# Audio tower kernel: weight staging moved into the expert-weight buffer, earlier release of two PSUM banks, and start-up and table-fill work reordered across engines

A Trainium2 kernel in raw Bass, reviewed for correctness before it was run.

## The reference

~~~python
import numpy as np
import jax
import jax.numpy as jnp
def _softmax(x, axis=-1):
    return jax.nn.softmax(x, axis=axis)
def _gelu(x):
    return jax.nn.gelu(x, approximate=True)
def _silu(x):
    return jax.nn.silu(x)
def _sigmoid(x):
    return jax.nn.sigmoid(x)
def _layernorm(x, axis=-1, eps=1e-05):
    m = jnp.mean(x, axis=axis, keepdims=True)
    v = jnp.var(x, axis=axis, keepdims=True)
    return (x - m) / jnp.sqrt(v + eps)
def _scatter_add(tgt, idx, src, axis=0):
    return tgt.at[idx].add(src)
def _segment_sum(src, seg, n):
    return jax.ops.segment_sum(src, seg, n)
kernel_name = 'mk_audio_tower_d1_tok_audfeat512_r4_4d97aa'
def setup_inputs(seed: int=0):
    np.random.seed(seed)
    _w = jnp.asarray
    def _rec_inputs():
        import jax
        import jax.numpy as jnp
        _rk = jax.random.key(seed)
        x = -0.00190633 + 1.00279 * jax.random.normal(jax.random.fold_in(_rk, 1), (16, 750, 7), jnp.float32)
        return x
    x = _rec_inputs()
    def _L0_tok_setup():
        import jax, jax.numpy as jnp
        import numpy as np
        SIG_DEPTH = 4
        def _outer(a, b):
            return (a[:, :, None] * b[:, None, :]).reshape(a.shape[0], -1)
        key = jax.random.key(seed)
        k1, k2 = jax.random.split(key)
        B, L, Cin = (64, 64, 7)
        out_dim = 128
        C = Cin + 1
        sig_channels = sum((C ** k for k in range(1, SIG_DEPTH + 1)))
        inp = jax.random.normal(k1, (B, L, Cin), dtype=jnp.float32)
        W = jax.random.normal(k2, (out_dim, sig_channels), dtype=jnp.float32) * 0.02
        b = jnp.zeros((out_dim,), dtype=jnp.float32)
        return {'inp': inp, 'W': W, 'b': b}
    _L0_tok_all = _L0_tok_setup()
    _L0_tok_in = {k: v for k, v in _L0_tok_all.items() if k in ('W', 'b')}
    del _L0_tok_all
    def _L0_attn_setup():
        import jax, jax.numpy as jnp
        import numpy as np
        B, N_CTX, D_MODEL = (2, 1024, 128)
        key = jax.random.key(seed)
        kx, kw = jax.random.split(key)
        x = jax.random.normal(kx, (B, N_CTX, D_MODEL), dtype=jnp.float32)
        W = jax.random.normal(kw, (D_MODEL, D_MODEL), dtype=jnp.float32) * 0.02
        return {'x': x, 'W': W}
    _L0_attn_all = _L0_attn_setup()
    _L0_attn_in = {k: v for k, v in _L0_attn_all.items() if k in ('W',)}
    del _L0_attn_all
    def _L0_ffn_setup():
        import jax, jax.numpy as jnp
        import numpy as np
        from jax import lax
        N_EXPERTS = 16
        TOP_K = 2
        D_MODEL = 128
        D_FF = 512
        key = jax.random.key(seed)
        ks = jax.random.split(key, 7)
        s_in = 1.0 / np.sqrt(D_MODEL)
        s_ff = 1.0 / np.sqrt(D_FF)
        x = jax.random.normal(ks[0], (2, 512, D_MODEL), dtype=jnp.float32)
        router_w = jax.random.uniform(ks[1], (N_EXPERTS, D_MODEL), jnp.float32, -s_in, s_in)
        router_b = jax.random.uniform(ks[2], (N_EXPERTS,), jnp.float32, -s_in, s_in)
        w1 = jax.random.uniform(ks[3], (N_EXPERTS, D_FF, D_MODEL), jnp.float32, -s_in, s_in)
        b1 = jax.random.uniform(ks[4], (N_EXPERTS, D_FF), jnp.float32, -s_in, s_in)
        w2 = jax.random.uniform(ks[5], (N_EXPERTS, D_MODEL, D_FF), jnp.float32, -s_ff, s_ff)
        b2 = jax.random.uniform(ks[6], (N_EXPERTS, D_MODEL), jnp.float32, -s_ff, s_ff)
        return {'x': x, 'router_w': router_w, 'router_b': router_b, 'w1': w1, 'b1': b1, 'w2': w2, 'b2': b2}
    _L0_ffn_all = _L0_ffn_setup()
    _L0_ffn_in = {k: v for k, v in _L0_ffn_all.items() if k in ('router_w', 'router_b', 'w1', 'b1', 'w2', 'b2')}
    del _L0_ffn_all
    return {'x': x, 'L0_tok_W': _L0_tok_in['W'], 'L0_tok_b': _L0_tok_in['b'], 'L0_attn_W': _L0_attn_in['W'], 'L0_ffn_router_w': _L0_ffn_in['router_w'], 'L0_ffn_router_b': _L0_ffn_in['router_b'], 'L0_ffn_w1': _L0_ffn_in['w1'], 'L0_ffn_b1': _L0_ffn_in['b1'], 'L0_ffn_w2': _L0_ffn_in['w2'], 'L0_ffn_b2': _L0_ffn_in['b2']}
def reference(x, L0_tok_W, L0_tok_b, L0_attn_W, L0_ffn_router_w, L0_ffn_router_b, L0_ffn_w1, L0_ffn_b1, L0_ffn_w2, L0_ffn_b2):
    import jax
    import jax.numpy as jnp
    def _L0_tok_ref(inp, W, b):
        import jax, jax.numpy as jnp
        import numpy as np
        SIG_DEPTH = 4
        def _outer(a, b):
            return (a[:, :, None] * b[:, None, :]).reshape(a.shape[0], -1)
        B, L, Cin = inp.shape
        t = jnp.broadcast_to(jnp.linspace(0.0, 1.0, L, dtype=inp.dtype)[None, :, None], (B, L, 1))
        x = jnp.concatenate([t, inp], axis=-1)
        C = Cin + 1
        d = SIG_DEPTH
        dx = jnp.transpose(x[:, 1:] - x[:, :-1], (1, 0, 2))
        init = tuple((jnp.zeros((B, C ** (k + 1)), x.dtype) for k in range(d)))
        def step(levels, v):
            e = [v]
            for k in range(1, d):
                e.append(_outer(e[-1], v) / (k + 1))
            new = []
            for k in range(d):
                acc = levels[k] + e[k]
                for i in range(k):
                    acc = acc + _outer(levels[i], e[k - 1 - i])
                new.append(acc)
            sig = jnp.concatenate(new, axis=-1)
            return (tuple(new), sig)
        _, sigs = jax.lax.scan(step, init, dx)
        sigs = jnp.transpose(sigs, (1, 0, 2))
        return sigs @ W.T + b
    def _L0_attn_ref(x, W):
        import jax, jax.numpy as jnp
        import numpy as np
        B, N_CTX, D_MODEL = (2, 1024, 128)
        n_ctx = x.shape[-2]
        K = jnp.einsum('bnd,ed->bne', x, W)
        causal = jnp.tril(jnp.ones((n_ctx, n_ctx), dtype=bool))
        mask = jnp.where(causal, 0.0, -jnp.inf).astype(x.dtype)
        scores = jnp.einsum('bqd,bkd->bqk', x, K) + mask
        attn = jax.nn.softmax(scores, axis=-1)
        return x + jnp.einsum('bqk,bkd->bqd', attn, K)
    def _L0_ffn_ref(x, router_w, router_b, w1, b1, w2, b2):
        import jax, jax.numpy as jnp
        import numpy as np
        from jax import lax
        N_EXPERTS = 16
        TOP_K = 2
        D_MODEL = 128
        D_FF = 512
        B, S, D = x.shape
        xt = x.reshape(-1, D)
        logits = xt @ router_w.T + router_b
        probs = jax.nn.softmax(logits, axis=-1)
        topk_p, topk_i = lax.top_k(probs, TOP_K)
        onehot = jax.nn.one_hot(topk_i, N_EXPERTS, dtype=probs.dtype)
        gates = jnp.sum(onehot * topk_p[..., None], axis=1)
        def expert_step(acc, packed):
            w1e, b1e, w2e, b2e, ge = packed
            h = jax.nn.gelu(xt @ w1e.T + b1e, approximate=False)
            y = h @ w2e.T + b2e
            return (acc + y * ge[:, None], None)
        out, _ = lax.scan(expert_step, jnp.zeros_like(xt), (w1, b1, w2, b2, gates.T))
        return out.reshape(B, S, D)
    h = _L0_tok_ref(x, L0_tok_W, L0_tok_b)
    h = h + _L0_attn_ref(_layernorm(h, axis=-1), L0_attn_W)
    h = h + _L0_ffn_ref(_layernorm(h, axis=-1), L0_ffn_router_w, L0_ffn_router_b, L0_ffn_w1, L0_ffn_b1, L0_ffn_w2, L0_ffn_b2)
    return h
_drawn_inputs = setup_inputs
def setup_inputs(seed=0):
    import zlib
    import numpy as np
    out = dict(_drawn_inputs(seed))
    spreads = {'L0_tok_b': (0.0, 2.0)}
    factors = {'L0_attn_W': 28.224,
     'L0_ffn_router_w': 8.0,
     'L0_ffn_router_b': 28.837,
     'L0_ffn_w1': 8.0,
     'L0_ffn_b1': 60.585,
     'L0_ffn_w2': 8.0,
     'L0_ffn_b2': 200.0}
    for name, (base, spread) in spreads.items():
        noise = np.random.default_rng([zlib.crc32(name.encode()), seed]).standard_normal(out[name].shape)
        drawn = base * np.exp(spread * noise) if base else spread * noise
        out[name] = jnp.asarray(drawn.astype(out[name].dtype))
    for name, factor in factors.items():
        out[name] = (out[name] * factor).astype(out[name].dtype)
    return out
~~~

## The kernel before

This version passed the check below.

Parts that the change does not touch are left out, as marked.

~~~python
from contextlib import ExitStack
import concourse.bass as bass
from concourse import mybir
F32 = mybir.dt.float32
F32R = mybir.dt.float32r
BF16 = mybir.dt.bfloat16
U32 = mybir.dt.uint32
ALU = mybir.AluOpType
ACT = mybir.ActivationFunctionType
AX = mybir.AxisListType
P = 128
B = 16
STEPS = 749
T = 6
LAST = STEPS - (T - 1) * P
C = 8
D = 128
E = 16
FF = 512
LH = 4
EPS = 1e-5
MASKED = -1e30
SLOT = 256
REGION = 12288
SLOTS = 110
SLOTX = SLOTS + 2
RING = 4
ROW = D + 4
DUMMY = E * REGION
SPILL = DUMMY + SLOT
OUT_ROWS = B * STEPS
assert (2 * OUT_ROWS + E * (SLOT - 1)) // SLOT <= SLOTS and OUT_ROWS + SLOT <= REGION
MAGIC = float(0x5F3759DF)
GROUPS = [[0, 1, 2], [3], [4], [5]]
PLACE = {0: 0, 2: P, 1: 4 * P, 3: 0, 4: 0, 5: 0}
# ... lines 36 to 47 left out
def build(nc, xa, xb, x0, w4, w3x, w3y, tok_b, attn_w, router_w, router_b, w1, b1, w2, b2, out):
    ctx = ExitStack()
    with ctx:
        def sb(name, shape, dt=F32):
            return ctx.enter_context(nc.sbuf_tensor(name, shape, dt))
        def sem(name):
            return ctx.enter_context(nc.semaphore(name))
        BT = B * T
# ... lines 56 to 138 left out
        slot_i = sb("slot_i", [P, 2, SLOTX], mybir.dt.int32)
        seen_i = sb("seen_i", [P, RING, SLOTX], mybir.dt.int32)
        fillrow = sb("fillrow", [P, E], mybir.dt.int32)
        xg = sb("xg", [P, 4, 2 * ROW])
        gate = sb("gate", [P, 2, 2])
        gtmp = sb("gtmp", [P, 2, 2, 2])
        destu = sb("destu", [P, RING, 2], U32)
        b1c = sb("b1c", [P, 2, 4])
        yr = sb("yr", [P, RING, 2 * D])
        zero1 = sb("zero1", [P, 2])
        sorted_x = nc.dram_tensor("sorted_x", [SPILL + B * SLOT, ROW], F32).ap()
        first_count = nc.dram_tensor("first_count", [1, RING], F32).ap()
        w1c = [inc3[:, 0, :], inc3[:, 1, :]]
        xTc = [loc3[:, 0, 0:SLOT], loc3[:, 1, 0:SLOT]]
        wstage_ctx = ExitStack()
        wstage = wstage_ctx.enter_context(nc.sbuf_tensor("wstage", [P, 2, 1024], F32))
        w4h = wstage_ctx.enter_context(nc.sbuf_tensor("w4h", [P, 6, 1024], F32R))
        w4l = wstage_ctx.enter_context(nc.sbuf_tensor("w4l", [P, 6, 1024], F32R))
        wstage_ctx.close()
        w2_all = sb("w2_all", [P, E * (FF // P), D])
        b2_all = sb("b2_all", [P, E * D])
        hTc = sb("hTc", [P, 2, 4, SLOT])
        psP = ctx.enter_context(nc.psum_tensor("psP", [P, 2, 512], F32))
        psA = ctx.enter_context(nc.psum_tensor("psA", [P, 2, 512], F32))
        psS = ctx.enter_context(nc.psum_tensor("psS", [P, 512], F32))
        psO = ctx.enter_context(nc.psum_tensor("psO", [P, 512], F32))
        psW = ctx.enter_context(nc.psum_tensor("psW", [P, 1024], F32))
        psH = [psP[:].rearrange("p a b -> p (a b)"), psA[:].rearrange("p a b -> p (a b)")]
        psX, psY = psS, [psO[:, 0:2 * D], psW[:, 0:2 * D]]
        ld = sem("loaded_small")
        ldw = [sem("loaded_w_a"), sem("loaded_w_b")]
        w_split = sem("w_split")
        w_hi = sem("w_hi")
        consts = sem("consts")
        pchain = sem("pool_chain")
        paths = sem("paths")
        inc2_ready, run2_ready, s2_sum = sem("inc2_ready"), sem("run2_ready"), sem("s2_sum")
        a2_ready = sem("a2_ready")
        inc3_ready, loc3_ready = sem("inc3_ready"), sem("loc3_ready")
        a3_sum, a3_hi, a3_lo = sem("a3_sum"), sem("a3_hi"), sem("a3_lo")
        pack_sum, pack_copied = sem("pack_sum"), sem("pack_copied")
        main_done, weighed, dy_ready = sem("main_done"), sem("weighed"), sem("dy_ready")
        path_sum, h_ready = sem("path_sum"), sem("h_ready")
        ch_pre, ch_run2, ch_setup = sem("ch_pre"), sem("ch_run2"), sem("ch_setup")
# ... lines 183 to 186 left out
        x1_scale, x1_upper, x2_scale, x2_upper = sem("x1_scale"), sem("x1_upper"), sem("x2_scale"), sem("x2_upper")
        ch_ln1, ch_ln2, ch_att = sem("ch_ln1"), sem("ch_ln2"), sem("ch_att")
        x2_ready, x2T_psum, x2T_ready, logits = sem("x2_ready"), sem("x2T_psum"), sem("x2T_ready"), sem("logits")
        lg_ready, pr_ready, gates_ready = sem("lg_ready"), sem("pr_ready"), sem("gates_ready")
        ch_fin = sem("ch_fin")
        h_stored = sem("h_stored")
        mask_ready, rank_psum, pos_ready, xrow_ready, scattered = (
            sem("mask_ready"), sem("rank_psum"), sem("pos_ready"), sem("xrow_ready"), sem("scattered"))
        spill_ready = sem("spill_ready")
        ch_pos = sem("ch_pos")
        counts, tiles_ready, tiles_sum, ind_ready, slot_sum, table = (
            sem("counts"), sem("tiles_ready"), sem("tiles_sum"), sem("ind_ready"), sem("slot_sum"), sem("table"))
        ch_tab = sem("ch_tab")
        filled = sem("filled")
        wl, wl2 = sem("w1_loaded"), sem("w2_loaded")
        xg_in = [sem(f"xg_in{k}") for k in range(4)]
        xT_psum, xT_ready, w1_ready, up, gelu, down = (
            sem("xT_psum"), sem("xT_ready"), sem("w1_ready"), sem("up"), sem("gelu_done"), sem("down"))
        meta_ready, y_ready, y_seen = sem("meta_ready"), sem("y_ready"), sem("y_seen")
        added = [sem(f"added{k}") for k in range(RING)]
        ch_y, ch_meta = sem("ch_y"), sem("ch_meta")
        st = sem("stored")
        rows_seen = sem("rows_seen")
        st1_done, st2_done = sem("st1_done"), sem("st2_done")
        v_cur_ready, ch_a2 = sem("v_cur_ready"), sem("ch_a2")
        block = ctx.enter_context(nc.Block())
        N_LN = 7 + 9
        N_PRE = 2
        N_FIN = 17
        N_POS = 10
        N_PC = 10
        N_CONST = 24 + 1
        @block.sync
        def _(sp):
            sp.dma_start(xas[:], xa).then_inc(ld, 16)
            sp.dma_start(xbs[:], xb).then_inc(ld, 16)
# ... lines 223 to 225 left out
            sp.dma_start(rb[:], router_b.broadcast_to([P, E])).then_inc(ld, 16)
            sp.dma_start(b1_all_e[:], b1.rearrange("e p c -> p e c")).then_inc(wl, 16)
            sp.wait_ge(pchain, N_PC)
            sp.dma_start(bias0[0:1, :], tok_b).then_inc(ld, 16)
            srcs = [w4[k * P:(k + 1) * P, :] for k in range(4)] + [w3x, w3y]
            for k, src in enumerate(srcs):
                if k >= 2:
                    sp.wait_ge(w_split, k - 1)
                sp.dma_start(wstage[:, k % 2, :], src).then_inc(ldw[k % 2], 16)
            sp.dma_start(w1_all[:], w1.rearrange("e p f -> p e f")).then_inc(wl, 16)
            sp.wait_ge(consts, N_CONST)
            sp.dma_start(out[OUT_ROWS:, :], fill[:, :, 0:D]).then_inc(st, 16)
            sp.dma_start(sorted_x[DUMMY:DUMMY + SLOT, :].rearrange("(p s) c -> p s c", s=2), fill[:]).then_inc(st, 16)
            def store(f):
                sp.wait_ge(attended, 4 * (f + 1))
                n = (T - 1) * P
                sp.dma_start(out[bass.ds(f * STEPS, n), :].rearrange("(t p) d -> p t d", p=P),
                             h1[:, 0:T - 1, :]).then_inc(h_stored, 16)
                sp.dma_start(out[bass.ds(f * STEPS + n, LAST), :], h1[0:LAST, T - 1, :]).then_inc(h_stored, 16)
            with sp.Fori(0, B) as f:
                store(f)
            sp.wait_ge(main_done, 2 * T * B)
            sp.wait_ge(w_split, 7)
            sp.dma_start(w2_all[:].rearrange("p (e c) d -> p e (c d)", e=E), w2.rearrange("e p c d -> p e (c d)")).then_inc(wl2, 16)
            sp.dma_start(b2_all[:], b2.rearrange("(a e) d -> a (e d)", a=1).broadcast_to([P, E * D])).then_inc(wl2, 16)
            sp.wait_ge(table, 1)
            for e in range(E):
                r = sp.value_load(fillrow[0:1, e:e + 1], min_val=0, max_val=DUMMY - SLOT)
                sp.dma_start(sorted_x[bass.ds(r, SLOT), :].rearrange("(p s) c -> p s c", s=2), fill[:])\
                    .then_inc(filled, 16)
            sp.wait_ge(filled, 16 * E)
            sp.wait_ge(scattered, 16 * 2 * T * B)
            sp.wait_ge(st, 32)
            sp.wait_ge(h_stored, 32 * B)
            def load_slot(j, k):
                after(sp, xT_psum, j - 3)
                after(sp, meta_ready, j - 3)
                r = sp.value_load(slot_i[0:1, 1, bass.ds(j, 1)] if not isinstance(j, int) else slot_i[0:1, 1, j:j + 1],
                                  min_val=0, max_val=DUMMY)
                sp.dma_start(xg[:, k, :], sorted_x[bass.ds(r, SLOT), :].rearrange("(p s) c -> p (s c)", s=2))\
                    .then_inc(xg_in[k], 16)
# ... lines 267 to 273 left out
            for k in range(RING):
                sp.wait_ge(added[k], 16 + 32 * len(range(k, SLOTS, RING)))
        @block.gpsimd
        def _(pool):
# ... lines 278 to 305 left out
            link(g.memset(fill[:], 0.0))
            g.memset(zero1[:, 0:2], 0.0).then_inc(consts, 1)
            g.memset(cnt[:, 0, :], 0.0).then_inc(consts, 1)
            link(g.memset(valid[:], 1.0))
# ... lines 310 to 316 left out
            link(g.memset(future[:], MASKED))
            g.affine_select(out=future[:], in_=future[:], compare_op=ALU.is_gt, fill=0.0, base=0,
                            pattern=[[1, P]], channel_multiplier=-1).then_inc(consts, 1)
            g.iota(iotai[:], [[0, T], [1, E]], base=0, channel_multiplier=0).then_inc(consts, 1)
            link.end()
            pool.wait_ge(consts, N_CONST - 1)
            g.tensor_copy(fill[:, :, D + 3], filli[:]).then_inc(consts, 1)
            pool.wait_ge(consts, N_CONST)
            pool.wait_ge(paths, 4)
            def run2_of(b):
                pool.wait_ge(inc2_ready, b + 1)
                after(pool, s2_sum, b)
                link = Link(pool, ch_run2, b * (T - 2), T - 2)
                for i in range(T - 1):
                    ins = g.tensor_tensor(run2[:, i + 1, :], run2[:, i, :], inc2[:, i, :], ALU.add)
# ... lines 332 to 335 left out
            def loc3_of(b, i, v):
                pool.wait_ge(a2_ready, b + 1)
                after(pool, a3_sum, 2 * T * b + 2 * i - 2)
                g.tensor_tensor(loc3[:, i % 2, :].rearrange("p (a c) -> p a c", c=C),
# ... lines 340 to 348 left out
            def scatter(f, i):
                for k in range(2):
                    g.indirect_dma_start(out=sorted_x, out_offset=bass.IndirectOffsetOnAxis(ap=posu[:, k, i:i + 1], axis=0),
                                         in_=xrow[:, i, :], in_offset=None).then_inc(scattered, 16)
            def rows_ready(f):
                pool.wait_ge(pos_ready, f + 1)
                pool.wait_ge(xrow_ready, f + 1)
                after(pool, rows_seen, f)
                g.tensor_tensor(zero1[:, 1:2], zero1[:, 0:1], zero1[:, 0:1], ALU.add).then_inc(rows_seen, 1)
            def body(b, tok, att, fin):
                if att:
# ... lines 360 to 385 left out
            def add_slot(j, k):
                cols = slice(j, j + 1) if isinstance(j, int) else bass.ds(j, 1)
                landed = [pool.value_load(seen_i[0:1, m, cols], min_val=16, max_val=16 + 32 * (SLOTS // RING + 1))
                          for m in range(RING)]
                pool.wait_ge(y_ready, j + 1)
                for m in range(RING):
                    pool.wait_ge(added[m], landed[m])
                after(pool, y_seen, j)
                g.tensor_tensor(zero1[:, 1:2], zero1[:, 0:1], zero1[:, 0:1], ALU.add).then_inc(y_seen, 1)
                for s in range(2):
                    g.indirect_dma_start(out=out, out_offset=bass.IndirectOffsetOnAxis(ap=destu[:, k, s:s + 1], axis=0),
                                         in_=yr[:, k, s * D:(s + 1) * D], in_offset=None,
                                         compute_op=ALU.add).then_inc(added[k], 16)
            pool.wait_ge(rows_seen, B)
            for k in range(RING):
                g.dma_start(first_count[:, k:k + 1], zero1[0:1, 0:1]).then_inc(added[k], 16)
            pool.wait_ge(table, 1)
            for j in range(SLOTS % RING):
                add_slot(j, j)
            with pool.Fori(0, SLOTS // RING) as n:
                for k in range(RING):
                    add_slot(n * RING + SLOTS % RING + k, (k + SLOTS) % RING)
        @block.scalar
        def _(act):
            a_ = nc.scalar
            for k in range(6):
                act.wait_ge(ldw[k % 2], 16 * (k // 2 + 1))
                a_.activation(w4h[:, k, :], wstage[:, k % 2, :], ACT.Copy).then_inc(w_hi, 1)
            act.wait_ge(consts, N_CONST)
            def hi_of(b, i):
                for h in range(2):
                    act.wait_ge(a3_sum, 2 * T * b + 2 * i + h + 1)
                    if h == 0:
                        after(act, main_done, 2 * T * b + 2 * i - 2)
                        if i > 0:
                            act.wait_ge(a3_lo, 2 * T * b + 2 * i)
                    for k in (2 * h, 2 * h + 1):
                        ins = a_.activation(a3h[:, i % 2, k * P:(k + 1) * P],
                                            psA[:, h, (k % 2) * 129:(k % 2) * 129 + P],
                                            ACT.Identity, bias=carry[:, i, k:k + 1])
                    ins.then_inc(a3_hi, 1)
            def packT_of(b, i):
                act.wait_ge(pack_sum, T * b + i + 1)
                a_.activation(packT[:, i % 2, :], psS[:, 0:256], ACT.Copy).then_inc(pack_copied, 1)
            def h_of(b, i):
                act.wait_ge(path_sum, T * b + i + 1)
                if i == 0:
                    after(act, h_saved, b)
                    after(act, x1_ready, b)
                    after(act, x1_upper, b)
                a_.activation(hb[:, i, :], psS[:, 0:P], ACT.Copy).then_inc(h_ready, 1)
            def upper_of(n, scaled, src, dst, nw, done):
                act.wait_ge(scaled, n + 1)
                for i in range(T // 2, T):
                    ins = a_.activation(dst[:, i, :], src[:, i, :], ACT.Identity, bias=nw[:, 5, i:i + 1],
                                        scale=nw[:, 3, i:i + 1])
                ins.then_inc(done, 1)
            def x1T_copy(a):
                act.wait_ge(x1T_psum, a + 1)
                a_.activation(x1T[:], psW[:, 0:T * P], ACT.Copy).then_inc(x1T_ready, 1)
            def k_copy(a):
                act.wait_ge(k_psum, a + 1)
                a_.activation(kT[:], psW[:, 0:T * P], ACT.Copy)
                a_.activation(kk[:, 4:6, :], psW[:, T * P:(T + 2) * P], ACT.Copy).then_inc(k_ready, 1)
            def exp_of(a, gi):
                act.wait_ge(negmax_ready, 4 * a + gi + 1)
                for q in GROUPS[gi]:
                    n = (q + 1) * P
# ... lines 454 to 456 left out
            def pT_copy(a, gi):
                n = max(PLACE[q] + (q + 1) * P for q in GROUPS[gi])
                act.wait_ge(pT_psum, 4 * a + gi + 1)
                a_.activation(probsT[:, 0:n], psW[:, 0:n], ACT.Copy).then_inc(pT_ready, 1)
            def x2T_copy(f):
                act.wait_ge(x2T_psum, f + 1)
                a_.activation(x2T[:], psW[:, 0:T * P], ACT.Copy).then_inc(x2T_ready, 1)
                after(act, scattered, 16 * 2 * T * f)
                act.wait_ge(x2_ready, f + 1)
                act.wait_ge(x2_upper, f + 1)
                a_.activation(xrow[:, :, 0:D], x2[:], ACT.Copy).then_inc(xrow_ready, 1)
            def router_exp(f):
                act.wait_ge(lg_ready, f + 1)
                a_.activation(pr[:], lg[:], ACT.Exp).then_inc(pr_ready, 1)
            def body(b, tok, att, fin):
                a, f = b - 1, b - 2
                if att:
                    h_of(a, T - 1)
                for i in range(T):
                    if tok and i + 1 < T:
                        hi_of(b, i + 1)
                        packT_of(b, i + 1)
                    if i == 1 and fin:
                        router_exp(f)
                    if tok and i >= 1:
                        h_of(b, i - 1)
                    if i == 0 and fin:
                        x2T_copy(f)
                    if att:
# ... lines 486 to 490 left out
                            exp_of(a, 0)
                        if i >= 2:
                            pT_copy(a, i - 2)
                            if i - 1 < 4:
                                exp_of(a, i - 1)
                if tok:
                    hi_of(b + 1, 0)
                    packT_of(b + 1, 0)
                if att:
                    upper_of(a, x2_scale, h1, x2, nw2, x2_upper)
            hi_of(0, 0)
            packT_of(0, 0)
            body(0, True, False, False)
            body(1, True, True, False)
            with act.Fori(2, B) as b:
                body(b, True, True, True)
            body(B, False, True, True)
            x2T_copy(B - 1)
            router_exp(B - 1)
            def xT_copy(j, u):
                act.wait_ge(xT_psum, j + 1)
                a_.activation(xTc[u], psX[:, 0:SLOT], ACT.Copy).then_inc(xT_ready, 1)
            def gelu_of(j, u):
                act.wait_ge(w1_ready, j + 1)
                for c in range(4):
                    if c % 2 == 0:
                        act.wait_ge(up, 2 * j + c // 2 + 1)
                    ins = a_.activation(hTc[:, u, c, :], psH[u][:, c * SLOT:(c + 1) * SLOT], ACT.Gelu,
                                        bias=b1c[:, u, c:c + 1])
                ins.then_inc(gelu, 1)
# ... lines 521 to 530 left out
        def _(dve):
# ... lines 532 to 534 left out
            link = Link(dve, ch_setup, 0, 8)
            d.tensor_tensor(v_all[:, 0:n0], xbs[:], xas[:], ALU.subtract).then_inc(paths, 1)
            x0b = x0s[:].rearrange("p (b c) -> p b c", c=C).unsqueeze(2).broadcast_to([P, B, T, C])
            link(d.tensor_tensor(xas[:].rearrange("p (b t c) -> p b t c", t=T, c=C),
# ... lines 539 to 547 left out
            link(d.tensor_copy(iota16[:], iotai[:]))
            d.tensor_copy(eoff[:], eoffi[:])
            d.tensor_copy(dest[:], desti[:])
            d.tensor_copy(iotaj[:], iotaji[:])
            link(d.tensor_copy(spill[:], spilli[:]))
            link(d.tensor_scalar(invalid[:], valid[:], -1.0, 1.0, ALU.mult, ALU.add))
            link(d.tensor_scalar(spill[:], spill[:], invalid[:], None, ALU.mult))
            link(d.tensor_scalar(invalid[:], invalid[:], float(SLOT), None, ALU.mult))
            link.end()
            for k in range(6):
                dve.wait_ge(w_hi, k + 1)
                d.tensor_tensor(w4l[:, k, :], wstage[:, k % 2, :], w4h[:, k, :].bitcast(F32),
                                ALU.subtract).then_inc(w_split, 1)
            dve.wait_ge(w_split, 6)
            d.tensor_copy(w4l[64:96, 5, :], w4h[64:96, 5, :].bitcast(F32)).then_inc(w_split, 1)
            def outer(out_, left, right, n, k):
                return d.tensor_tensor(out_, left.unsqueeze(n).broadcast_to(k),
                                       right.unsqueeze(n - 1).broadcast_to(k), ALU.mult)
            def inc2_of(b):
                cols = bass.ds(b * (T * C), T * C)
                flat = v_nxt[:].rearrange("p t c -> p (t c)")
                after(dve, loc3_ready, T * (b - 1) + 2)
                after(dve, s2_sum, b)
                link = Link(dve, ch_pre, b * N_PRE, N_PRE)
                link(d.tensor_scalar(flat, v_all[:, cols], 1.0, None, ALU.mult))
                k4 = [P, T, C, C]
                v4 = v_nxt[:].unsqueeze(2).broadcast_to(k4)
                for src, dst in ((a1_all, inc2), (b1_all, t1), (d1_all, t2)):
                    left = src[:, cols].rearrange("p (t c) -> p t c", c=C).unsqueeze(3).broadcast_to(k4)
                    ins = d.tensor_tensor(dst[:].rearrange("p t (i j) -> p t i j", j=C), left, v4, ALU.mult)
                    if dst is inc2:
                        ins.then_inc(inc2_ready, 1)
                link(ins)
                link.end()
            def a2_of(b):
                s2 = psS[:, 0:T * 64].rearrange("p (t n) -> p t n", n=64)
                dve.wait_ge(s2_sum, b + 1)
                after(dve, loc3_ready, T * b)
                after(dve, pack_sum, T * b)
                link = Link(dve, ch_a2, 3 * b, 3)
                cols = bass.ds(b * (T * C), T * C)
                a1v = a1_all[:, cols].rearrange("p (t c) -> p t c", c=C)
                link(d.tensor_scalar(pack[:, :, 192:200].bitcast(F32R), a1v, 1.0, None, ALU.mult))
                d.tensor_tensor(pack[:, :, 200:208], a1v, pack[:, :, 192:200], ALU.subtract)
                d.tensor_copy(pack[:, :, 224:232], pack[:, :, 192:200])
                d.scalar_tensor_tensor(c2[:], s2, 0.5, t2[:], ALU.mult, ALU.add)
                link(d.tensor_tensor(a2[:], s2, t1[:], ALU.add))
                link(d.tensor_copy(pack[:, :, 0:64].bitcast(F32R), a2[:]))
                d.tensor_tensor(pack[:, :, 64:128], a2[:], pack[:, :, 0:64], ALU.subtract)
                d.tensor_copy(pack[:, :, 128:192], pack[:, :, 0:64]).then_inc(a2_ready, 1)
                link.end()
            def inc3_of(b, i, v):
                after(dve, a3_sum, 2 * T * b + 2 * i - 2)
                d.tensor_tensor(inc3[:, i % 2, :].rearrange("p (a c) -> p a c", c=C),
                                a2[:, i, :].unsqueeze(2).broadcast_to([P, 64, C]),
                                v[:, i, :].unsqueeze(1).broadcast_to([P, 64, C]),
                                ALU.mult).then_inc(inc3_ready, 1)
# ... lines 605 to 615 left out
            def weigh(b, i, h):
# ... lines 617 to 629 left out
                if h == 1:
                    after(dve, path_sum, T * b + i - 1)
                    dve.wait_ge(weighed, n0 + 2 * LH)
                    d.tensor_tensor(dy[:, i % 2, :], dyp[:, 0, :], dyp[:, 1, :], ALU.add).then_inc(dy_ready, 1)
            def norm(link, stats, src, dst, rest, nw, scaled):
                for i in rest:
                    ins = d.bn_stats(stats[:, i, :], src[:, i, :])
# ... lines 637 to 665 left out
            def k_copy(a):
                dve.wait_ge(k_psum, a + 1)
                d.tensor_copy(kk[:, 0:4, :], psO[:].rearrange("p (k e) -> p k e", e=D)).then_inc(k_ready2, 1)
            def negmax_of(a, gi):
                dve.wait_ge(scores, 4 * a + gi + 1)
# ... lines 671 to 701 left out
            def router_logits(f):
# ... lines 703 to 707 left out
                d.tensor_tensor(lg[:], lg[:], r6[:, 0, :].unsqueeze(2).broadcast_to([P, T, E]),
                                ALU.subtract).then_inc(lg_ready, 1)
                return link
            def wide(x):
# ... lines 712 to 727 left out
            def choices(link):
                choose(link, 1)
                link(d.tensor_tensor(mask[:], sel[:, 1, :, :], sel[:, 2, :, :], ALU.add))
                d.tensor_scalar(mask[:, T - 1, :], mask[:, T - 1, :], valid[:], None, ALU.mult).then_inc(mask_ready, 1)
                link.end()
            def positions(f):
                link = Link(dve, ch_pos, f * N_POS, N_POS)
                dve.wait_ge(rank_psum, f + 1)
                d.tensor_reduce(cnt[:, 1, :], mask[:].rearrange("p t e -> p e t"), AX.X, ALU.add)
                link(d.tensor_tensor(tpos[:], psO[:, 0:T * E].rearrange("p (t e) -> p t e", e=E), eoff[:], ALU.add))
                for k in range(2):
                    link(d.tensor_tensor(sel[:, 0, :, :], sel[:, 1 + k, :, :], tpos[:], ALU.mult))
                    link(d.tensor_reduce(pos[:, k, :], sel[:, 0, :, :], AX.X, ALU.add))
                last = pos[:, :, T - 1]
                link(d.tensor_scalar(last, last, valid[:], None, ALU.mult))
                link(d.tensor_tensor(last, last, spill[:], ALU.add))
                after(dve, scattered, 16 * 2 * T * f)
                d.tensor_scalar(posu[:], pos[:], 1.0, None, ALU.mult)
                link(d.tensor_scalar(spill[:], spill[:], invalid[:], None, ALU.add))
# ... lines 747 to 751 left out
                link.end()
                d.tensor_copy(pos[:, 0, 0:1], pos[:, 0, 0:1]).then_inc(pos_ready, 1)
            def body(b, tok, att, fin):
                a, f = b - 1, b - 2
# ... lines 756 to 802 left out
                    ln2(a)
            inc2_of(0)
            a2_of(0)
            inc3_of(0, 0, v_nxt)
            inc3_of(0, 1, v_nxt)
            lo_of(0, 0)
            body(0, True, False, False)
            body(1, True, True, False)
            with dve.Fori(2, B) as b:
                body(b, True, True, True)
            body(B, False, True, True)
            last = router_logits(B - 1)
            router_probs(B - 1, last)
            choose(last, 0)
            choices(last)
            positions(B - 1)
            link = Link(dve, ch_tab, 0, 12)
            dve.wait_ge(counts, 1)
            link(d.tensor_scalar(tiles_i[0:E, :], psO[0:E, 0:1], 1.0 / SLOT, (SLOT - 1) / SLOT - 0.5 + 0.5 / SLOT,
                                 ALU.mult, ALU.add))
            d.tensor_copy(tiles_f[0:E, 0:1], tiles_i[0:E, :]).then_inc(tiles_ready, 1)
# ... lines 824 to 840 left out
            link.end()
            d.tensor_copy(slot_i[:, 0, :], slot_f[:, 0, :]).then_inc(table, 1)
            dve.wait_ge(table, 1)
            def w1_of(j, u, ex):
                after(dve, up, 2 * j - 2)
# ... lines 846 to 849 left out
            def meta_of(j, u, k, n):
                rows = xg[:, k, :].rearrange("p (s c) -> p s c", s=2)
                ev = slot_f[:, 0, j:j + 1] if isinstance(j, int) else slot_f[:, 0, bass.ds(j, 1)]
                if not isinstance(n, int) or n > 0:
                    dve.wait_ge(added[k], 16 + 32 * n)
                after(dve, y_ready, j - 1)
                link = Link(dve, ch_meta, j * 1, 1)
# ... lines 857 to 892 left out
        def _(pe):
# ... lines 894 to 903 left out
            def a3_of(b, i):
# ... lines 905 to 907 left out
                for k in range(4):
# ... lines 909 to 912 left out
                    if k % 2:
                        ins.then_inc(a3_sum, 1)
            def pack_of(b, i):
                pe.wait_ge(a2_ready, b + 1)
                after(pe, h_ready, T * b + (-1, 0, 0, 1, 2, 3)[i])
                after(pe, pack_copied, T * b + i)
                t_.transpose(psS[:, 0:P], pack[:, i, 0:P], ident[:])
                t_.transpose(psS[:, P:2 * P], pack[:, i, P:2 * P], ident[:]).then_inc(pack_sum, 1)
            def main_of(b, i, h):
                after(pe, weighed, LH * (2 * T * b + 2 * i + h - 1))
                if h == 0:
                    pe.wait_ge(a3_lo, 2 * T * b + 2 * i + 2)
                    pe.wait_ge(pack_copied, T * b + i + 1)
                o = psP[:, h, :]
                cols = slice(h * 512, h * 512 + 512)
                first = True
                for k in range(4):
                    hi, lo = (x[:, i % 2, k * P:(k + 1) * P] for x in (a3h, a3l))
                    for left, right in ((lo, w4h), (hi, w4l), (hi, w4h)):
                        t_.matmul(o, left, right[:, k, cols], start=first, stop=False)
                        first = False
                t_.matmul(o, packT[:, i % 2, P:2 * P], w4l[:, 5, cols], start=False, stop=False)
                t_.matmul(o, packT[:, i % 2, 0:P], w4h[:, 4, cols], start=False, stop=True)\
                    .then_inc(main_done, 1)
            def path_of(b, i):
                pe.wait_ge(dy_ready, T * b + i + 1)
                if i >= 1:
                    pe.wait_ge(h_ready, T * b + i)
                if i <= 3:
                    pe.wait_ge(pack_copied, T * b + i + 3)
                elif i == 4:
                    pe.wait_ge(a2_ready, b + 2)
                else:
                    pe.wait_ge(pack_copied, T * (b + 1) + 1)
                o = psS[:, 0:P]
                t_.matmul(o, upto[:], dy[:, i % 2, :], start=True, stop=False)
                left, right = (ones[:], bias0[:]) if i == 0 else (last_row[:], hb[:, i - 1, :])
                t_.matmul(o, left, right, start=False, stop=True).then_inc(path_sum, 1)
# ... lines 951 to 986 left out
                        ins = t_.transpose(psW[:, c:c + P], probs[:, c:c + P], ident[:])
                ins.then_inc(pT_psum, 1)
            def pv_of(a, gi):
                pe.wait_ge(pT_ready, 4 * a + gi + 1)
                if gi == 0:
                    pe.wait_ge(k_ready2, a + 1)
                    after(pe, pos_ready, a)
                else:
                    pe.wait_ge(attended, 4 * a + gi)
                for s, q in enumerate(GROUPS[gi]):
                    for k in range(q + 1):
                        c = PLACE[q] + k * P
                        ins = t_.matmul(psO[:, s * D:(s + 1) * D], probsT[:, c:c + P], kk[:, k, :],
                                        start=(k == 0), stop=(k == q))
                ins.then_inc(pv_psum, 1)
# ... lines 1002 to 1014 left out
            def rank_of(f):
                pe.wait_ge(mask_ready, f + 1)
                o = psO[:, 0:T * E]
                t_.matmul(o, before[:, 0:P], mask[:].rearrange("p t e -> p (t e)"), start=True, stop=False)
                for i in range(T - 1):
                    t_.matmul(psO[:, (i + 1) * E:T * E], ones[:],
                              mask[:, i, :].unsqueeze(1).broadcast_to([P, T - 1 - i, E]), start=False, stop=False)
                t_.matmul(o, ones[:], cnt[:, 0, :].unsqueeze(1).broadcast_to([P, T, E]), start=False, stop=True)\
                    .then_inc(rank_psum, 1)
            def body(b, tok, att, fin):
                a, f = b - 1, b - 2
                if att:
                    path_of(a, T - 1)
                for i in range(T):
                    if tok:
                        if i + 1 < T:
                            a3_of(b, i + 1)
                            pack_of(b, i + 1)
                        else:
                            s2_of(b + 1)
                        main_of(b, i, 0)
                        if i >= 1:
                            path_of(b, i - 1)
                    if fin and i == 0:
                        x2T_of(f)
                    if att:
# ... lines 1041 to 1046 left out
                    if tok:
                        main_of(b, i, 1)
                    if fin and i == 0:
                        logits_of(f)
                    if att:
                        if i == 0:
                            x1T_of(a)
                        if i >= 2:
                            pv_of(a, i - 2)
                        if 1 <= i < 5:
                            scores_of(a, i - 1)
                if tok:
                    a3_of(b + 1, 0)
                    pack_of(b + 1, 0)
            pe.wait_ge(ld, 16 * 7)
            s2_of(0)
            a3_of(0, 0)
            pack_of(0, 0)
            pe.wait_ge(w_split, 7)
            body(0, True, False, False)
            body(1, True, True, False)
            with pe.Fori(2, B) as b:
                body(b, True, True, True)
            body(B, False, True, True)
            x2T_of(B - 1)
            logits_of(B - 1)
            rank_of(B - 1)
            pe.wait_ge(pos_ready, B)
            t_.matmul(psS[:, 0:E], ones[:], cnt[:, 0, :], start=True, stop=True)
            t_.matmul(psO[0:E, 0:1], cnt[:, 0, :], ones[:, 0:1], start=True, stop=True).then_inc(counts, 1)
            pe.wait_ge(tiles_ready, 1)
            t_.matmul(psO[0:E, 16:17], upto[0:E, 0:E], tiles_f[0:E, 0:1], start=True, stop=True).then_inc(tiles_sum, 1)
            pe.wait_ge(ind_ready, 1)
            t_.matmul(psS[:, 0:2 * SLOTX], ones[0:E, :], ind[0:E, :, :].rearrange("p a j -> p (a j)"),
# ... lines 1081 to 1108 left out
            def slot(j, u, k1, n1):
                up_of(j, u)
                xT_of(j + 1, 1 - u, k1, n1)
                if not isinstance(j, int) or j > 0:
                    down_of(j - 1, 1 - u, expert_of(j - 1))
            pe.wait_ge(table, 1)
            pe.wait_ge(wl2, 32)
            xT_of(0, 0, 0, 0)
# ... lines 1117 to 1122 left out
def kernel(x, L0_tok_W, L0_tok_b, L0_attn_W, L0_ffn_router_w, L0_ffn_router_b, L0_ffn_w1, L0_ffn_b1,
# ... lines 1124 to 1136 left out
    W = np.asarray(L0_tok_W)
# ... lines 1138 to 1153 left out
    aps = {k: nc.dram_tensor(k, a.shape, mybir.dt.from_np(a.dtype), kind="ExternalInput").ap()
           for k, a in arrays.items()}
    out = nc.dram_tensor("out", (OUT_ROWS + SLOT, D), F32, kind="ExternalOutput").ap()
# ... lines 1157 to 1159 left out
~~~

## The change

The change shortens the start-up and several waits in the main loop. The token weights are staged in the still unused `w1_all` buffer, six stages at once, and split into high and low parts after the first batch's paths have been started, with the first matmuls waiting slice by slice. Two new semaphores, `s2_read` and `rank_read`, release `psS` and `psO` as soon as they have been read. The pack transposes go ahead of the level-3 matmuls, and the tail fill of the expert regions is shared between two DMA-issuing engines.

~~~diff
--- before.py
+++ after.py
@@ -147,15 +147,15 @@
         yr = sb("yr", [P, RING, 2 * D])
         zero1 = sb("zero1", [P, 2])
         sorted_x = nc.dram_tensor("sorted_x", [SPILL + B * SLOT, ROW], F32).ap()
         first_count = nc.dram_tensor("first_count", [1, RING], F32).ap()
+        wstage = [w1_all[:, 2 * k:2 * k + 2, :].rearrange("p e f -> p (e f)") for k in range(6)]
         w1c = [inc3[:, 0, :], inc3[:, 1, :]]
         xTc = [loc3[:, 0, 0:SLOT], loc3[:, 1, 0:SLOT]]
-        wstage_ctx = ExitStack()
-        wstage = wstage_ctx.enter_context(nc.sbuf_tensor("wstage", [P, 2, 1024], F32))
-        w4h = wstage_ctx.enter_context(nc.sbuf_tensor("w4h", [P, 6, 1024], F32R))
-        w4l = wstage_ctx.enter_context(nc.sbuf_tensor("w4l", [P, 6, 1024], F32R))
-        wstage_ctx.close()
+        split_ctx = ExitStack()
+        w4h = split_ctx.enter_context(nc.sbuf_tensor("w4h", [P, 6, 1024], F32R))
+        w4l = split_ctx.enter_context(nc.sbuf_tensor("w4l", [P, 6, 1024], F32R))
+        split_ctx.close()
         w2_all = sb("w2_all", [P, E * (FF // P), D])
         b2_all = sb("b2_all", [P, E * D])
         hTc = sb("hTc", [P, 2, 4, SLOT])
         psP = ctx.enter_context(nc.psum_tensor("psP", [P, 2, 512], F32))
@@ -165,16 +165,16 @@
         psW = ctx.enter_context(nc.psum_tensor("psW", [P, 1024], F32))
         psH = [psP[:].rearrange("p a b -> p (a b)"), psA[:].rearrange("p a b -> p (a b)")]
         psX, psY = psS, [psO[:, 0:2 * D], psW[:, 0:2 * D]]
         ld = sem("loaded_small")
-        ldw = [sem("loaded_w_a"), sem("loaded_w_b")]
+        ldw = [sem(f"loaded_w{k}") for k in range(6)]
         w_split = sem("w_split")
         w_hi = sem("w_hi")
         consts = sem("consts")
         pchain = sem("pool_chain")
         paths = sem("paths")
         inc2_ready, run2_ready, s2_sum = sem("inc2_ready"), sem("run2_ready"), sem("s2_sum")
-        a2_ready = sem("a2_ready")
+        a2_ready, s2_read = sem("a2_ready"), sem("s2_read")
         inc3_ready, loc3_ready = sem("inc3_ready"), sem("loc3_ready")
         a3_sum, a3_hi, a3_lo = sem("a3_sum"), sem("a3_hi"), sem("a3_lo")
         pack_sum, pack_copied = sem("pack_sum"), sem("pack_copied")
         main_done, weighed, dy_ready = sem("main_done"), sem("weighed"), sem("dy_ready")
@@ -189,10 +189,10 @@
         x2_ready, x2T_psum, x2T_ready, logits = sem("x2_ready"), sem("x2T_psum"), sem("x2T_ready"), sem("logits")
         lg_ready, pr_ready, gates_ready = sem("lg_ready"), sem("pr_ready"), sem("gates_ready")
         ch_fin = sem("ch_fin")
         h_stored = sem("h_stored")
-        mask_ready, rank_psum, pos_ready, xrow_ready, scattered = (
-            sem("mask_ready"), sem("rank_psum"), sem("pos_ready"), sem("xrow_ready"), sem("scattered"))
+        mask_ready, rank_psum, rank_read, pos_ready, xrow_ready, scattered = (
+            sem("mask_ready"), sem("rank_psum"), sem("rank_read"), sem("pos_ready"), sem("xrow_ready"), sem("scattered"))
         spill_ready = sem("spill_ready")
         ch_pos = sem("ch_pos")
         counts, tiles_ready, tiles_sum, ind_ready, slot_sum, table = (
             sem("counts"), sem("tiles_ready"), sem("tiles_sum"), sem("ind_ready"), sem("slot_sum"), sem("table"))
@@ -212,9 +212,9 @@
         block = ctx.enter_context(nc.Block())
         N_LN = 7 + 9
         N_PRE = 2
         N_FIN = 17
-        N_POS = 10
+        N_POS = 9
         N_PC = 10
         N_CONST = 24 + 1
         @block.sync
         def _(sp):
@@ -228,11 +228,10 @@
             sp.wait_ge(pchain, N_PC)
             sp.dma_start(bias0[0:1, :], tok_b).then_inc(ld, 16)
             srcs = [w4[k * P:(k + 1) * P, :] for k in range(4)] + [w3x, w3y]
             for k, src in enumerate(srcs):
-                if k >= 2:
-                    sp.wait_ge(w_split, k - 1)
-                sp.dma_start(wstage[:, k % 2, :], src).then_inc(ldw[k % 2], 16)
+                sp.dma_start(wstage[k], src).then_inc(ldw[k], 16)
+            sp.wait_ge(w_split, 6)
             sp.dma_start(w1_all[:], w1.rearrange("e p f -> p e f")).then_inc(wl, 16)
             sp.wait_ge(consts, N_CONST)
             sp.dma_start(out[OUT_ROWS:, :], fill[:, :, 0:D]).then_inc(st, 16)
             sp.dma_start(sorted_x[DUMMY:DUMMY + SLOT, :].rearrange("(p s) c -> p s c", s=2), fill[:]).then_inc(st, 16)
@@ -248,9 +247,9 @@
             sp.wait_ge(w_split, 7)
             sp.dma_start(w2_all[:].rearrange("p (e c) d -> p e (c d)", e=E), w2.rearrange("e p c d -> p e (c d)")).then_inc(wl2, 16)
             sp.dma_start(b2_all[:], b2.rearrange("(a e) d -> a (e d)", a=1).broadcast_to([P, E * D])).then_inc(wl2, 16)
             sp.wait_ge(table, 1)
-            for e in range(E):
+            for e in range(0, E, 2):
                 r = sp.value_load(fillrow[0:1, e:e + 1], min_val=0, max_val=DUMMY - SLOT)
                 sp.dma_start(sorted_x[bass.ds(r, SLOT), :].rearrange("(p s) c -> p s c", s=2), fill[:])\
                     .then_inc(filled, 16)
             sp.wait_ge(filled, 16 * E)
@@ -321,8 +320,10 @@
             link.end()
             pool.wait_ge(consts, N_CONST - 1)
             g.tensor_copy(fill[:, :, D + 3], filli[:]).then_inc(consts, 1)
             pool.wait_ge(consts, N_CONST)
+            for k in range(RING):
+                g.dma_start(first_count[:, k:k + 1], zero1[0:1, 0:1]).then_inc(added[k], 16)
             pool.wait_ge(paths, 4)
             def run2_of(b):
                 pool.wait_ge(inc2_ready, b + 1)
                 after(pool, s2_sum, b)
@@ -396,10 +397,8 @@
                     g.indirect_dma_start(out=out, out_offset=bass.IndirectOffsetOnAxis(ap=destu[:, k, s:s + 1], axis=0),
                                          in_=yr[:, k, s * D:(s + 1) * D], in_offset=None,
                                          compute_op=ALU.add).then_inc(added[k], 16)
             pool.wait_ge(rows_seen, B)
-            for k in range(RING):
-                g.dma_start(first_count[:, k:k + 1], zero1[0:1, 0:1]).then_inc(added[k], 16)
             pool.wait_ge(table, 1)
             for j in range(SLOTS % RING):
                 add_slot(j, j)
             with pool.Fori(0, SLOTS // RING) as n:
@@ -407,11 +406,8 @@
                     add_slot(n * RING + SLOTS % RING + k, (k + SLOTS) % RING)
         @block.scalar
         def _(act):
             a_ = nc.scalar
-            for k in range(6):
-                act.wait_ge(ldw[k % 2], 16 * (k // 2 + 1))
-                a_.activation(w4h[:, k, :], wstage[:, k % 2, :], ACT.Copy).then_inc(w_hi, 1)
             act.wait_ge(consts, N_CONST)
             def hi_of(b, i):
                 for h in range(2):
                     act.wait_ge(a3_sum, 2 * T * b + 2 * i + h + 1)
@@ -473,10 +469,10 @@
                 if att:
                     h_of(a, T - 1)
                 for i in range(T):
                     if tok and i + 1 < T:
+                        packT_of(b, i + 1)
                         hi_of(b, i + 1)
-                        packT_of(b, i + 1)
                     if i == 1 and fin:
                         router_exp(f)
                     if tok and i >= 1:
                         h_of(b, i - 1)
@@ -493,21 +489,29 @@
                             pT_copy(a, i - 2)
                             if i - 1 < 4:
                                 exp_of(a, i - 1)
                 if tok:
+                    packT_of(b + 1, 0)
                     hi_of(b + 1, 0)
-                    packT_of(b + 1, 0)
                 if att:
                     upper_of(a, x2_scale, h1, x2, nw2, x2_upper)
+            for k in range(6):
+                act.wait_ge(ldw[k], 16)
+                a_.activation(w4h[:, k, :], wstage[k], ACT.Copy).then_inc(w_hi, 1)
+            packT_of(0, 0)
             hi_of(0, 0)
-            packT_of(0, 0)
             body(0, True, False, False)
             body(1, True, True, False)
             with act.Fori(2, B) as b:
                 body(b, True, True, True)
             body(B, False, True, True)
             x2T_copy(B - 1)
             router_exp(B - 1)
+            act.wait_ge(table, 1)
+            for e in range(1, E, 2):
+                r = act.value_load(fillrow[0:1, e:e + 1], min_val=0, max_val=DUMMY - SLOT)
+                act.dma_start(sorted_x[bass.ds(r, SLOT), :].rearrange("(p s) c -> p s c", s=2), fill[:])\
+                    .then_inc(filled, 16)
             def xT_copy(j, u):
                 act.wait_ge(xT_psum, j + 1)
                 a_.activation(xTc[u], psX[:, 0:SLOT], ACT.Copy).then_inc(xT_ready, 1)
             def gelu_of(j, u):
@@ -553,14 +557,8 @@
             link(d.tensor_scalar(invalid[:], valid[:], -1.0, 1.0, ALU.mult, ALU.add))
             link(d.tensor_scalar(spill[:], spill[:], invalid[:], None, ALU.mult))
             link(d.tensor_scalar(invalid[:], invalid[:], float(SLOT), None, ALU.mult))
             link.end()
-            for k in range(6):
-                dve.wait_ge(w_hi, k + 1)
-                d.tensor_tensor(w4l[:, k, :], wstage[:, k % 2, :], w4h[:, k, :].bitcast(F32),
-                                ALU.subtract).then_inc(w_split, 1)
-            dve.wait_ge(w_split, 6)
-            d.tensor_copy(w4l[64:96, 5, :], w4h[64:96, 5, :].bitcast(F32)).then_inc(w_split, 1)
             def outer(out_, left, right, n, k):
                 return d.tensor_tensor(out_, left.unsqueeze(n).broadcast_to(k),
                                        right.unsqueeze(n - 1).broadcast_to(k), ALU.mult)
             def inc2_of(b):
@@ -583,16 +581,17 @@
                 s2 = psS[:, 0:T * 64].rearrange("p (t n) -> p t n", n=64)
                 dve.wait_ge(s2_sum, b + 1)
                 after(dve, loc3_ready, T * b)
                 after(dve, pack_sum, T * b)
-                link = Link(dve, ch_a2, 3 * b, 3)
+                link = Link(dve, ch_a2, 2 * b, 2)
+                d.scalar_tensor_tensor(c2[:], s2, 0.5, t2[:], ALU.mult, ALU.add)
+                d.tensor_tensor(a2[:], s2, t1[:], ALU.add).then_inc(s2_read, 1)
                 cols = bass.ds(b * (T * C), T * C)
                 a1v = a1_all[:, cols].rearrange("p (t c) -> p t c", c=C)
                 link(d.tensor_scalar(pack[:, :, 192:200].bitcast(F32R), a1v, 1.0, None, ALU.mult))
                 d.tensor_tensor(pack[:, :, 200:208], a1v, pack[:, :, 192:200], ALU.subtract)
                 d.tensor_copy(pack[:, :, 224:232], pack[:, :, 192:200])
-                d.scalar_tensor_tensor(c2[:], s2, 0.5, t2[:], ALU.mult, ALU.add)
-                link(d.tensor_tensor(a2[:], s2, t1[:], ALU.add))
+                dve.wait_ge(s2_read, b + 1)
                 link(d.tensor_copy(pack[:, :, 0:64].bitcast(F32R), a2[:]))
                 d.tensor_tensor(pack[:, :, 64:128], a2[:], pack[:, :, 0:64], ALU.subtract)
                 d.tensor_copy(pack[:, :, 128:192], pack[:, :, 0:64]).then_inc(a2_ready, 1)
                 link.end()
@@ -733,9 +732,12 @@
             def positions(f):
                 link = Link(dve, ch_pos, f * N_POS, N_POS)
                 dve.wait_ge(rank_psum, f + 1)
                 d.tensor_reduce(cnt[:, 1, :], mask[:].rearrange("p t e -> p e t"), AX.X, ALU.add)
-                link(d.tensor_tensor(tpos[:], psO[:, 0:T * E].rearrange("p (t e) -> p t e", e=E), eoff[:], ALU.add))
+                dve.wait_ge(mask_ready, f + 1)
+                d.tensor_tensor(tpos[:], psO[:, 0:T * E].rearrange("p (t e) -> p t e", e=E), eoff[:], ALU.add)\
+                    .then_inc(rank_read, 1)
+                dve.wait_ge(rank_read, f + 1)
                 for k in range(2):
                     link(d.tensor_tensor(sel[:, 0, :, :], sel[:, 1 + k, :, :], tpos[:], ALU.mult))
                     link(d.tensor_reduce(pos[:, k, :], sel[:, 0, :, :], AX.X, ALU.add))
                 last = pos[:, :, T - 1]
@@ -805,8 +807,14 @@
             a2_of(0)
             inc3_of(0, 0, v_nxt)
             inc3_of(0, 1, v_nxt)
             lo_of(0, 0)
+            for k in range(6):
+                dve.wait_ge(w_hi, k + 1)
+                d.tensor_tensor(w4l[:, k, :], wstage[k], w4h[:, k, :].bitcast(F32),
+                                ALU.subtract).then_inc(w_split, 1)
+            dve.wait_ge(w_split, 6)
+            d.tensor_copy(w4l[64:96, 5, :], w4h[64:96, 5, :].bitcast(F32)).then_inc(w_split, 1)
             body(0, True, False, False)
             body(1, True, True, False)
             with dve.Fori(2, B) as b:
                 body(b, True, True, True)
@@ -925,13 +933,18 @@
                     pe.wait_ge(pack_copied, T * b + i + 1)
                 o = psP[:, h, :]
                 cols = slice(h * 512, h * 512 + 512)
                 first = True
+                start = isinstance(b, int) and T * b + i + h == 0
                 for k in range(4):
+                    if start:
+                        pe.wait_ge(w_split, k + 1)
                     hi, lo = (x[:, i % 2, k * P:(k + 1) * P] for x in (a3h, a3l))
                     for left, right in ((lo, w4h), (hi, w4l), (hi, w4h)):
                         t_.matmul(o, left, right[:, k, cols], start=first, stop=False)
                         first = False
+                if start:
+                    pe.wait_ge(w_split, 7)
                 t_.matmul(o, packT[:, i % 2, P:2 * P], w4l[:, 5, cols], start=False, stop=False)
                 t_.matmul(o, packT[:, i % 2, 0:P], w4h[:, 4, cols], start=False, stop=True)\
                     .then_inc(main_done, 1)
             def path_of(b, i):
@@ -940,9 +953,9 @@
                     pe.wait_ge(h_ready, T * b + i)
                 if i <= 3:
                     pe.wait_ge(pack_copied, T * b + i + 3)
                 elif i == 4:
-                    pe.wait_ge(a2_ready, b + 2)
+                    pe.wait_ge(s2_read, b + 2)
                 else:
                     pe.wait_ge(pack_copied, T * (b + 1) + 1)
                 o = psS[:, 0:P]
                 t_.matmul(o, upto[:], dy[:, i % 2, :], start=True, stop=False)
@@ -989,9 +1002,9 @@
             def pv_of(a, gi):
                 pe.wait_ge(pT_ready, 4 * a + gi + 1)
                 if gi == 0:
                     pe.wait_ge(k_ready2, a + 1)
-                    after(pe, pos_ready, a)
+                    after(pe, rank_read, a)
                 else:
                     pe.wait_ge(attended, 4 * a + gi)
                 for s, q in enumerate(GROUPS[gi]):
                     for k in range(q + 1):
@@ -1027,10 +1040,10 @@
                     path_of(a, T - 1)
                 for i in range(T):
                     if tok:
                         if i + 1 < T:
+                            pack_of(b, i + 1)
                             a3_of(b, i + 1)
-                            pack_of(b, i + 1)
                         else:
                             s2_of(b + 1)
                         main_of(b, i, 0)
                         if i >= 1:
@@ -1055,15 +1068,14 @@
                             pv_of(a, i - 2)
                         if 1 <= i < 5:
                             scores_of(a, i - 1)
                 if tok:
+                    pack_of(b + 1, 0)
                     a3_of(b + 1, 0)
-                    pack_of(b + 1, 0)
             pe.wait_ge(ld, 16 * 7)
             s2_of(0)
+            pack_of(0, 0)
             a3_of(0, 0)
-            pack_of(0, 0)
-            pe.wait_ge(w_split, 7)
             body(0, True, False, False)
             body(1, True, True, False)
             with pe.Fori(2, B) as b:
                 body(b, True, True, True)
~~~

## The check

The check is the build for the chip, then a run in the instruction-level simulator with its race detector on. The run must end, and the outputs must be finite and agree with the reference within bounds. The ways it can end:

A. it passes
B. a data race: two accesses to the same memory (SBUF, PSUM or DRAM) that nothing orders, a PSUM bank conflict among them
C. a semaphore race: a wait that different increments can meet, or an increment or clear that is not ordered with a wait and can change what the wait sees
D. deadlock or hang: instructions wait on each other for ever, whether the build finds the cycle, the simulator stops, or the run times out
E. NaN or inf turns up in an output or on the way
F. wrong values: finite, but they differ from the reference by more than the check allows
G. a read of memory that was never written or still holds another tile's data, or an access out of bounds
H. the build refuses the kernel: no space, an operand or instruction that the hardware rules do not allow, or a check of the builder such as low-precision accumulation
I. the chip stops the program with an error

## The review, before the run

**Staging inside `w1_all`.** `wstage[k]` covers experts 2k and 2k+1, which is 2 × 512 = 1024 columns. Six stages use 12 of the 16 experts, so no two stages overlap. ACT reads stage k after `act.wait_ge(ldw[k], 16)`, and each `ldw` semaphore gets exactly one DMA. DVE reads it after `w_hi` k+1. The real `w1` load waits for `w_split` 6, by which time all six subtractions, and the ACT reads before them, are done. The seventh increment reads only `w4h`. The residual doubt is whether the omitted allocations alias `w1_all` with set-up data, because the stage loads now start without a wait on DVE. Nothing shown suggests that they do.

**SBUF reuse.** `w4h` and `w4l` take 48 KiB per partition. `w2_all`, `b2_all` and `hTc` take 32 + 8 + 8 = 48 KiB over them. The loads wait for `main_done` 192 and `w_split` 7. `hTc` is written only after `up`, which PE issues after every main matmul.

**First matmuls.** PE no longer waits for `w_split` before `body(0)`. `main_of(0,0,0)` waits for `w_split` k+1 per slice and for 7 before using slices 4 and 5. `start` is true only for integer b with b = i = h = 0, and later matmuls follow in PE order.

**Start-up cycle.** DVE now splits after `lo_of(0, 0)`, which needs ACT's `hi_of(0,0)`. ACT's weight loop precedes that and needs only the SP loads and the constants. SP blocks on `w_split` 6 after issuing all six loads and `bias0`. No cycle appears.

**Pack before a3.** This is the place that deserves the least trust. Formerly `hi_of(b,i+1)`, with its `main_done` wait, came before the write to `packT[:, (i+1)%2]`. That wait is now later. However, `packT_of` waits for `pack_sum`, raised by `pack_of(b,i+1)`, which PE issues after `main_of(b,i-1,1)`, the last reader of that half. PE completes in order, so the reuse is covered. The same holds for `pack_of(b+1,0)` across the batch boundary.

For a deadlock through `h_ready`, it would have to depend on the a3 that is now issued later. `pack_of(b,i+1)` needs at most `h_of(b,i-2)`, in ACT's previous iteration. That needs `a3_of(b,i)` at most, already issued.

**`s2_read`.** Both reads of `psS` in `a2_of` now come first, and the second carries the increment. DVE is in order, so the c2 read is done too. `path_of(b,4)` waits for b+2, which is `a2_of(b+1)`. `pack_of` still waits for `a2_ready` before reading `pack`. DVE waits for `s2_read` b+1 before reading `a2`. The earlier overwrite of `a2` is safe against `inc3_of(b-1,5)`: PE consumed that `inc3` before `s2_of(b)`, whose `s2_sum` DVE awaits. `c2` keeps its `loc3_ready` wait. The chain falls from 3 links to 2, matching `Link(dve, ch_a2, 2 * b, 2)`.

**`rank_read`.** The increment sits on the only visible read of `psO` in `positions`, and `pv_of(a,0)` waits for count a, meaning `positions(a-1)`. `cnt` and `mask` for the next rank stay guarded by `mask_ready`. One link is removed, so `N_POS` of 9 agrees with the old 10. The extra `mask_ready` wait does no harm.

**`filled`.** SP issues 8 fills and ACT 8, giving 16 × 16 = 256. The only wait is for the full 256, so no subset can meet it. The regions are disjoint. ACT waits for `table` before loading `fillrow`, and computing the table visibly needs no later ACT work.

**`first_count`.** The DMAs read `zero1[0:1, 0:1]` after every constant is complete. `rows_ready` writes only column 1. Each `added[k]` still starts with 16, so every later count is unchanged.

**Other.** Six semaphores are added. The arithmetic, dtypes and operand shapes are unchanged, so the values should match.

Chances: A 84%, B 6%, C 2%, D 4%, E 0.5%, F 1.5%, G 0.5%, H 1%, I 0.5%.

Forecast: A.

## The result

The version passed the check.

## Which parts matter

Each of these was run through the same check:

- the change without its part at lines 737 to 934 (from `link(d.tensor_tensor(tpos[:], psO[:, 0:T * E].rearrange("p (t e) -> p `) of the kernel before: was refused by the build ("AssertionError: (10, 9) /   line 811, in _: body(b, True, True, True) /   line 789, in body: positions(f)")

## Why

No fault appeared, so this explains what holds the change together. One run with a part left out is shown, and it decides one point only.

**The link count in `positions`.** The change moves the `tpos` read out of the link chain and sets `N_POS = 9`. With that part left out, the build refused the kernel with `AssertionError: (10, 9)`, traced to `positions(f)`. So an assertion met during the build compares the links made with the declared number, and 9 is right only with the new body. The omitted part also held the moved weight split and the waits in `main_of`. The build stopped before either could be tested.

**`rank_read`.** The increment rides on the instruction that reads `psO[:, 0:T * E]`. `pv_of(a, 0)` waits with `after(pe, rank_read, a)`, which is the increment of `positions(a-1)`, so the matmuls of `pv_of` write `psO` only after that read. `dve.wait_ge(rank_read, f + 1)` also replaces the removed link, ordering the write of `tpos` before the multiplications that read it. `cnt` for the next rank is reached only through `mask_ready`, which DVE raises after the previous `positions`.

**`s2_read`.** Both reads of `psS` in `a2_of` now come first, with the increment on the second. `path_of(b, 4)` waits for `s2_read` at b + 2, which is `a2_of(b + 1)`. With the increment on the `c2` instruction instead, PE could have overwritten `psS` under the `a2` read (not run). `dve.wait_ge(s2_read, b + 1)` before the copy of `a2` stands in for the removed link. The Trainium skill's VectorE page says a read after a write on the same engine can be stale without a semaphore.

**Stages in `w1_all`.** The six stages cover experts 0 to 11, 1024 columns each, without overlap. ACT waits on the stage's own `ldw[k]`, DVE waits on `w_hi`, and the real load waits with `sp.wait_ge(w_split, 6)`. Since DVE split k follows ACT copy k, six splits close both readers. Without that wait, the expert weights could land on stages still being read (not run).

**First matmuls and start-up order.** On DVE the split comes after `lo_of(0, 0)`. On ACT the weight copies come before `packT_of(0, 0)` and `hi_of(0, 0)`. On PE `pack_of(0, 0)` and `a3_of(0, 0)` come before the first wait on `w_split` in `main_of(0, 0, 0)`. So nothing needed to reach the split stands behind a wait for it. Slice k needs `w_split` k + 1, and slices 4 and 5 need 7. Every later matmul follows these on PE.

**Pack ahead of a3.** ACT now writes `packT[:, (i+1) % 2]` before the `main_done` wait in `hi_of(b, i+1)`. The last reader of that half is `main_of(b, i-1, 1)`. PE issues it before `pack_of(b, i+1)`, whose `pack_sum` ACT awaits. A third pack issued before that matmul would have broken this (not run).

**Fills.** SP issues eight and ACT eight, and 16 × 16 = 256 meets `sp.wait_ge(filled, 16 * E)`. Without the ACT half, SP would stop at 128 (not run).

**`first_count`.** Each `added[k]` still receives its 16 once, only earlier. The source column `zero1[:, 0:1]` is not written again in the code shown.

The evidence does not show that each new wait is needed. The wait on `mask_ready` in `positions` looks implied already by `rank_psum`. Nor does the evidence give a measured time.

## On a chip

The pass does not show that the earlier handovers of `psS` and `psO` run clean on silicon, where the skill's PSUM page says two engines on one bank and quadrant at once raise an error and return wrong data. The code attaches `s2_read` to the second of two reading instructions and `rank_read` to the one visible reading instruction; that page says an increment attached to an engine instruction fires when the instruction completes. No chip run is shown.

## The review in hindsight

The forecast was right. The step that decided it was tracing each moved wait to the last access it has to cover. For the reordered pack it found that `pack_sum` is "raised by `pack_of(b,i+1)`, which PE issues after `main_of(b,i-1,1)`, the last reader of that half". That replaces the protection lost when the `main_done` wait moved later.

The count "One link is removed, so `N_POS` of 9 agrees with the old 10" is confirmed by the run without that part, which stopped on `(10, 9)`.

The start-up paragraph named the new dependency of the split on `lo_of(0, 0)` and followed it through ACT and SP. The largest single share of the review's doubt, 6%, lay on a data race, and it named possible aliasing of `w1_all`. The passing run found no race. One bound was too tight: `h_of(b,i-2)` holds for i from 1 to 4, but `pack_of(b,1)` waits for `h_of(b-1,5)` and `pack_of(b+1,0)` for `h_of(b,4)`. PE issues the `path_of` that feeds each of them before the pack, so the conclusion stands.

## What to carry to other kernels

When a link in a counted chain is replaced by a semaphore of its own, change the declared count in the same edit; here the build refused a mismatch of 10 against 9. When a buffer is released earlier, put the increment on its last reader, check that every other reader, on any engine, is finished by then, and find a new guard for everything else the old, later wait protected. When a one-time set-up step moves behind work on its own engine, list what each engine issues before its first wait on that step, and look there for a cycle.
